# Graph attention over edges followed by a routed six-expert feed-forward layer

A Trainium2 kernel in raw Bass, and a series of changes to it. Each change is traced through the code, then its result is given.

The kernel projects the nodes into attention features, walks the edges in 444 steps of 512 edges, and then runs a router and six experts over blocks of 896 nodes. In an edge step the vector engine builds one-hot tiles, running maxima and weighted messages, the tensor engine sums them per node window in `bank[6]` or `bank[7]`, and the scalar engine copies and scales. Each engine runs its own instruction stream, software-pipelined so that step `k` also finishes work of steps `k - 1` and `k - 2`; `iterate` peels the first and last steps, and `on(off)` switches off the parts whose step does not exist. Ring buffers have six slots, and the eight PSUM banks are reused, some of them by parity. Every order between engines comes from semaphores; in the step and block loops the counts grow with the step or block number.

## The inputs

The reference program's inputs, by name, type and shape:

~~~text
x: float32 [6250, 256]
src: int32 [200000]
dst: int32 [200000]
L0_gnn_W: float32 [256, 256]
L0_gnn_att_src: float32 [4, 64]
L0_gnn_att_dst: float32 [4, 64]
L0_gnn_bias: float32 [256]
L0_ffn_router_w1: float32 [256, 128]
L0_ffn_router_b1: float32 [128]
L0_ffn_router_w2: float32 [128, 6]
L0_ffn_router_b2: float32 [6]
L0_ffn_expert_w1: float32 [6, 256, 256]
L0_ffn_expert_b1: float32 [6, 256]
L0_ffn_expert_w2: float32 [6, 256, 256]
L0_ffn_expert_b2: float32 [6, 256]
L0_ffn_expert_w3: float32 [6, 256, 256]
L0_ffn_expert_b3: float32 [6, 256]
~~~

## The kernel

This version passes the check below. Parts that the changes do not touch are left out, as marked.

~~~python
from contextlib import ExitStack
import concourse.bass as bass
from concourse import mybir
N_NODES, DIM, N_EDGES = 6250, 256, 200000
HEADS, HEAD_DIM = 4, 64
EXPERTS, ROUTER_H = 6, 128
SLOPE, LN_EPS, SUM_EPS = 0.2, 1e-5, 1e-16
P = 128
NW = -(-N_NODES // P)
LAST_ROWS = N_NODES - (NW - 1) * P
TILES = 4
GE = TILES * P
NG = -(-N_EDGES // GE)
UNROLL = 6
STEPS = -(-(NG + NW - 1) // UNROLL) * UNROLL
CHUNKS = 4
assert STEPS <= CHUNKS * P and NG <= CHUNKS * P
HC = HEAD_DIM + 1
ROW = HEADS * HC
BIG = 1.0e30
CAP = 1.0e18
PAD_DST = 1 << 20
BW = 7
NB = NW // BW
BN = BW * P
HALF = BN // 2
def block_parts(has_next):
    order = []
    for e in range(EXPERTS):
        if has_next and e >= 2:
            order.append((("sum", "norm", "turn", "route")[e - 2], None))
        if has_next or e + 1 < EXPERTS:
            order.append(("h1", e + 1))
        order.append(("h2", e))
        if e:
            order.append(("out", e - 1))
    return order + [("out", EXPERTS - 1)]
def gnn_moe_program(nc, x, src, dst, gat_w, att_src, att_dst, gat_bias, r_w1, r_b1, r_w2, r_b2,
                    e_w1, e_b1, e_w2, e_b2, e_w3, e_b3, out):
    f32, i32, bf16 = mybir.dt.float32, mybir.dt.int32, mybir.dt.bfloat16
    ALU, ACT, AX = mybir.AluOpType, mybir.ActivationFunctionType, mybir.AxisListType
    src_pad = nc.dram_tensor("src_pad", [NG + 1, GE], i32, kind="Internal").ap()
    dst_pad = nc.dram_tensor("dst_pad", [NG + 1, GE], i32, kind="Internal").ap()
    node_rows = nc.dram_tensor("node_rows", [NW * P, ROW], f32, kind="Internal").ap()
    flag_rows = nc.dram_tensor("flag_rows", [CHUNKS * P, TILES, HEADS, P], f32, kind="Internal").ap()
    window_list = nc.dram_tensor("window_list", [CHUNKS * P], i32, kind="Internal").ap()
    with ExitStack() as ctx:
        def sb(name, cols, dt=f32, parts=P):
            return ctx.enter_context(nc.sbuf_tensor(name, [parts, cols], dt))
        def sem(name):
            return ctx.enter_context(nc.semaphore(name))
        def sems(name, n):
            return [sem(f"{name}{i}") for i in range(n)]
        acc = sb("acc", NW * ROW)
        state = sb("state", NW * 8)
        parts3 = sb("parts3", NW * 24, bf16)
        ident = sb("ident", P)
        ident_b = sb("ident_b", P, bf16)
        iota_b = sb("iota_b", P, bf16)
        waug = sb("waug", 2 * (ROW + HEADS))
# ... lines 61 to 71 left out
        columns = column_data[:, :].rearrange("p (s c) -> p s c", c=3 * TILES)
        flag_ring = sb("flag_ring", UNROLL * P, parts=16)
        scan_ring = sb("scan_ring", UNROLL * P, parts=16)
        idx_ring = sb("idx_ring", UNROLL * TILES, i32)
        col_ring = sb("col_ring", UNROLL * 2 * TILES)
# ... lines 77 to 79 left out
        top_e = sb("top_e", HEADS)
        top_l = sb("top_l", HEADS)
        fall = sb("fall", UNROLL * HEADS)
        keep = sb("keep", UNROLL * HEADS)
# ... lines 84 to 88 left out
        def rows(u):
            return arena[:, rows_at + u * TILES * ROW:rows_at + (u + 1) * TILES * ROW]
        def onehot32(u):
            return arena[:, oh_at + u * TILES * P:oh_at + (u + 1) * TILES * P]
        def onehot(u):
            return arena[:, ohb_at + u * TILES * P // 2:ohb_at + (u + 1) * TILES * P // 2].bitcast(bf16)
        def onehot_t(u):
            return arena[:, oht_at + u * TILES * P // 2:oht_at + (u + 1) * TILES * P // 2].bitcast(bf16)
# ... lines 97 to 140 left out
        bank = [ctx.enter_context(nc.psum_tensor(f"bank{i}", [P, 512], f32)) for i in range(8)]
# ... lines 142 to 175 left out
        N_BOUNDS = 8
        N_WEIGHTS = 4 + 3 * EXPERTS + 3 + 1
        @block.sync
        def _(sp):
# ... lines 180 to 189 left out
            def load_x(b, to, done):
                last = P if b < NB - 1 else LAST_ROWS
                sp.dma_start(to[:, 0:(BW - 1) * DIM].rearrange("p (t d) -> p t d", d=DIM),
                             x[b * BN:b * BN + (BW - 1) * P, :].rearrange("(t p) d -> p t d", p=P)).then_inc(done, 16)
                sp.dma_start(to[0:last, (BW - 1) * DIM:BW * DIM],
                             x[b * BN + (BW - 1) * P:b * BN + (BW - 1) * P + last, :]).then_inc(done, 16)
            load_x(0, y[0], x_in[0])
            load_x(1, y[1], x_in[1])
            for k in range(2):
                o = k * (ROW + HEADS)
                sp.dma_start(waug[:, o:o + ROW].rearrange("p (h c) -> p h c", c=HC)[:, :, 0:HEAD_DIM],
                             gat_w[k * P:(k + 1) * P, :].rearrange("p (h c) -> p h c", c=HEAD_DIM)).then_inc(gat_in, 16)
            sp.dma_start(attb[:, 0:DIM], att_src.rearrange("h c -> (h c)").partition_broadcast(P)).then_inc(gat_in, 16)
            sp.dma_start(attb[:, DIM:2 * DIM], att_dst.rearrange("h c -> (h c)").partition_broadcast(P)).then_inc(gat_in, 16)
# ... lines 204 to 241 left out
            def load_flags(s, u):
                sp.dma_start(flag_ring[:, u * P:(u + 1) * P],
                             flag_rows[bass.ds(s, 1), :, :, :].rearrange("s j h e -> (s j h) e")).then_inc(flags_in[u], 16)
            for s in range(UNROLL):
                load_flags(s, s)
# ... lines 247 to 265 left out
        def _(pool):
            pool.memset(pads[0:1, 0:GE], 0).then_inc(pads_set, 1)
            pool.memset(pads[0:1, GE:2 * GE], PAD_DST).then_inc(pads_set, 1)
            pool.memset(ident[:, :], 0.0).then_inc(const_step, 1)
            pool.memset(ident_b[:, :], 0.0).then_inc(const_step, 1)
            pool.memset(tri, 1.0).then_inc(const_step, 1)
            pool.wait_ge(const_step, 3)
# ... lines 273 to 277 left out
            pool.iota(iota_b[:, :], [[1, P]], base=0, channel_multiplier=0,
                      allow_small_or_imprecise_dtypes=True).then_inc(consts, 1)
            pool.iota(iota_step, [[1, CHUNKS * P]], base=1, channel_multiplier=0,
                      allow_small_or_imprecise_dtypes=True).then_inc(consts, 1)
            pool.iota(step_no, [[P, CHUNKS]], base=1, channel_multiplier=1,
                      allow_small_or_imprecise_dtypes=True).then_inc(consts, 1)
            pool.iota(rev[:, :], [[0, BW], [-1, EXPERTS]], base=EXPERTS, channel_multiplier=0,
                      allow_small_or_imprecise_dtypes=True).then_inc(consts, 1)
            pool.memset(ones, 1.0).then_inc(consts, 1)
            pool.memset(eps[:, :], LN_EPS).then_inc(consts, 1)
            pool.wait_ge(groups_set, 1)
            for q in range(CHUNKS):
                for to, table in ((dst_i, dst_pad), (src_i, src_pad)):
                    pool.indirect_dma_start(to[:, q * GE:(q + 1) * GE], None, table,
                                            bass.IndirectOffsetOnAxis(ap=group_no[:, q:q + 1], axis=0)).then_inc(group_rows_in, 16)
            pool.wait_ge(node_rows_out, 16 * NB)
            def gather(u):
                for j in range(TILES):
                    pool.indirect_dma_start(rows(u)[:, j * ROW:(j + 1) * ROW], None, node_rows,
                                            bass.IndirectOffsetOnAxis(ap=idx_ring[:, u * TILES + j:u * TILES + j + 1], axis=0)
                                            ).then_inc(rows_in[u], 16)
# ... lines 299 to 307 left out
        FIRST_IT, LAST_IT = 2, STEPS // UNROLL - 1
        def iterate(eng, body):
            for k in range(-1, FIRST_IT * UNROLL):
                body(k // UNROLL, k % UNROLL, lambda off: 0 <= k + off < STEPS)
            with eng.Fori(FIRST_IT, LAST_IT) as it:
                for u in range(UNROLL):
                    body(it, u, lambda off: True)
            for k in range(LAST_IT * UNROLL, STEPS + 2):
                body(k // UNROLL, k % UNROLL, lambda off: 0 <= k + off < STEPS)
        def iterate_blocks(eng, run):
            with eng.Fori(0, NB // 2) as it:
                for par in range(2):
                    run(it * 2 + par, par, True)
            run(NB - 1, (NB - 1) % 2, False)
        @block.scalar
        def _(act):
            act.wait_ge(consts, 9)
            def p1_std_of(b):
                act.wait_ge(p1_var, BW * (b + 1))
                act.activation(std[b % 2][:, :].unsqueeze(2), mv3[b % 2][:, :].rearrange("p (t two) -> p t two", two=2)[:, :, 1:2],
                               ACT.Sqrt, bias=eps[:, 0:1]).then_inc(p1_std, 1)
# ... lines 329 to 348 left out
            def stage_columns(it, u):
                at = columns[:, bass.ds(it * UNROLL + u, 1), :]
                act.activation(idx_ring[:, u * TILES:(u + 1) * TILES], at[:, :, 2 * TILES:3 * TILES].rearrange("p s c -> p (s c)"),
                               ACT.Copy).then_inc(idx_ready, 1)
                act.activation(col_ring[:, u * 8:u * 8 + 8], at[:, :, 0:2 * TILES].rearrange("p s c -> p (s c)"),
                               ACT.Copy).then_inc(cols_set, 1)
# ... lines 355 to 357 left out
            def window_of(it, u):
                return act.value_load(windows[0:1, bass.ds(it * UNROLL + u, 1)], min_val=0, max_val=NW - 1)
            def act_iter(it, u, on):
                k = it * UNROLL + u
                v = (u - 1) % UNROLL
# ... lines 363 to 365 left out
                if on(-2):
# ... lines 367 to 369 left out
                    if on(-3):
                        act.wait_ge(added, k - 2)
                    act.nop(nofuse=True)
                    for h in range(HEADS):
# ... lines 374 to 385 left out
                if on(1):
                    n = (u + 1) % UNROLL
                    act.wait_ge(onehot_set, k + 2)
                    act.activation(onehot32(n), onehot(n), ACT.Copy).then_inc(onehot32_set, 1)
                    act.wait_ge(oht_ps, k + 2)
                    act.activation(onehot_t(n), bank[n % 2][:, :].bitcast(bf16)[:, 0:TILES * P], ACT.Copy).then_inc(oht_set, 1)
                    w = seen[n] = window_of(it + (u + 1) // UNROLL, n)
                    act.activation(part_ring[:, n * 24:(n + 1) * 24], parts3[:, bass.ds(w * 24, 24)], ACT.Copy).then_inc(parts_set, 1)
            iterate(act, act_iter)
            act.wait_ge(weights_in, 16 * N_WEIGHTS)
            act.wait_ge(added, STEPS)
            def front_act(b, par, piece):
                if piece == "norm":
# ... lines 399 to 413 left out
                elif piece == "route":
# ... lines 415 to 417 left out
                    act.activation(rt[:, 7 * 42 + 7:7 * 42 + 14], rt[:, 7 * 42:7 * 42 + 7], ACT.Exp).then_inc(p3_e2_out, 1)
            def hidden_act(s, par, e, layer):
                to, bias, ready, done = ((h1t[par], eb1, h1_ps, h1_set), (h2t[par], eb2, h2_ps, h2_set))[layer]
                for m in range(2):
                    for half in range(2):
                        i = 2 * m + half
                        act.wait_ge(ready, s * 4 + (i + 1))
                        act.activation(to[:, m * BN + half * HALF:m * BN + (half + 1) * HALF], bank[i][:, 0:HALF],
                                       ACT.Relu, bias=bias[:, 2 * e + m:2 * e + m + 1]).then_inc(done, 1)
# ... lines 427 to 430 left out
            def act_block(b, par, has_next):
                for kind, e in block_parts(has_next):
                    if kind in ("sum", "norm", "turn", "route"):
                        front_act(b + 1, 1 - par, kind)
                    elif kind == "h1":
                        hidden_act(b * EXPERTS + e, e % 2, e % EXPERTS, 0)
                    elif kind == "h2":
                        hidden_act(b * EXPERTS + e, e % 2, e, 1)
            iterate_blocks(act, act_block)
        @block.tensor
        def _(pe):
            pe.wait_ge(consts, 9)
            def p1_turn(t):
                pe.wait_ge(p1_xn, t + 1)
                if t >= 2:
                    pe.wait_ge(p1_xt, t - 1)
                b, i = t // BW, t % BW
                for kk in range(2):
                    last = pe.transpose(bank[t % 2][:, kk * P:(kk + 1) * P], xn0[b % 2][:, i * DIM + kk * P:i * DIM + (kk + 1) * P], ident[:, :])
                last.then_inc(p1_xt_ps, 1)
            def p1_project(t):
                s = t % 2
                pe.wait_ge(p1_xt, t + 1)
                if t >= 2:
                    pe.wait_ge(p1_ad, t - 1)
                for kk in range(2):
                    last = pe.matmul(bank[2 + s][:, 0:ROW + HEADS], xnt0[:, s * DIM + kk * P:s * DIM + (kk + 1) * P],
                                     waug[:, kk * (ROW + HEADS):(kk + 1) * (ROW + HEADS)], start=(kk == 0), stop=(kk == 1))
                last.then_inc(p1_h, 1)
            p1_turn(0)
            pe.wait_ge(waug_set, 1)
            for t in range(NW):
# ... lines 463 to 465 left out
                if t == 0:
                    pe.wait_ge(before_set, 1)
                    pe.matmul(bank[6][:, 0:CHUNKS], tri, width[:, :, 1:2].rearrange("p c o -> p (c o)"), start=True, stop=False)
                    pe.matmul(bank[6][:, 0:CHUNKS], ones, shifted, start=False, stop=True).then_inc(cum_ps, 1)
                    pe.wait_ge(before_set, 2)
                    for q in range(CHUNKS):
                        for c in range(CHUNKS):
                            last = pe.matmul(bank[7][:, 2 * q:2 * q + 2], before[:, c * 512 + q * P:c * 512 + (q + 1) * P],
                                             width[:, c, :], start=(c == 0), stop=(c == CHUNKS - 1))
                    last.then_inc(found_ps, 1)
            pe.wait_ge(least_turn, 1)
            pe.transpose(bank[6][0:HEADS, 0:P], least[:, 0:HEADS], ident[:, :]).then_inc(least_ps, 1)
            pe.wait_ge(least_row, 1)
            pe.matmul(bank[7][:, 0:HEADS], ones[0:HEADS, :], least[0:HEADS, 8:12], start=True, stop=True).then_inc(least_all, 1)
            pe.wait_ge(sched_set, 1)
            n = 0
            for q in range(CHUNKS):
                for of in (rel_q, end_q, src_f):
                    if n >= 2:
                        pe.wait_ge(col_copied, n - 1)
                    for j in range(TILES):
                        last = pe.transpose(bank[4 + n % 2][:, j * P:(j + 1) * P], of[:, q * GE + j * P:q * GE + (j + 1) * P], ident[:, :])
                    last.then_inc(col_ps, 1)
                    n += 1
            def pe_iter(it, u, on):
                k = it * UNROLL + u
                v = (u - 1) % UNROLL
                def sum_rows(tiles):
                    for j in tiles:
                        last = pe.matmul(bank[6 + v % 2][:, 0:ROW], onehot32(v)[:, j * P:(j + 1) * P],
                                         rows(v)[:, j * ROW:(j + 1) * ROW], start=(j == 0), stop=(j == TILES - 1))
                    return last
                if on(0):
                    pe.wait_ge(scanned, k + 1)
                    pe.nop(nofuse=True)
                    pe.transpose(bank[3][:, 0:16], scan_ring[:, u * P:(u + 1) * P], ident[0:16, 0:16]).then_inc(scan_ps, 1)
                if on(1):
                    n = (u + 1) % UNROLL
                    pe.wait_ge(onehot_set, k + 2)
                    if on(-1):
                        pe.wait_ge(oht_set, k)
                    for j in range(TILES):
                        last = pe.transpose(bank[n % 2][:, :].bitcast(bf16)[:, j * P:(j + 1) * P], onehot(n)[:, j * P:(j + 1) * P], ident_b[:, :])
                    last.then_inc(oht_ps, 1)
                if on(0):
                    pe.wait_ge(seg_set, k + 1)
                    for j in range(TILES):
                        last = pe.matmul(bank[4][:, j * 4:j * 4 + 4], onehot(u)[:, j * P:(j + 1) * P],
                                         seg_ring[:, u * 16 + j * 4:u * 16 + j * 4 + 4], start=True, stop=True)
                    last.then_inc(px_ps, 1)
                if on(-1):
                    pe.wait_ge(onehot32_set, k)
                    pe.wait_ge(msg_set, k)
                    sum_rows(range(0, TILES // 2))
                if on(0):
                    pe.wait_ge(oht_set, k + 1)
                    pe.wait_ge(newmax_set, k + 1)
                    for j in range(TILES):
                        for part in range(3):
                            last = pe.matmul(bank[5][:, j * 8:j * 8 + 8], onehot_t(u)[:, j * P:(j + 1) * P],
                                             part_ring[:, u * 24 + part * 8:u * 24 + part * 8 + 8],
                                             start=(part == 0), stop=(part == 2))
                    last.then_inc(ex_ps, 1)
                if on(1):
                    n = (u + 1) % UNROLL
                    pe.wait_ge(rows_in[n], (it + (u + 1) // UNROLL + 1) * (16 * TILES))
                    scores = rows(n).rearrange("p (r c) -> p r c", c=HC)[:, :, HEAD_DIM:HC].rearrange("p r o -> p (r o)")
                    pe.transpose(bank[2][0:16, 0:P], scores, ident[:, :]).then_inc(score_ps, 1)
                if on(-1):
                    sum_rows(range(TILES // 2, TILES)).then_inc(agg_ps, 1)
            iterate(pe, pe_iter)
            pe.wait_ge(weights_in, 16 * N_WEIGHTS)
            def front_pe(b, par, piece):
                if piece != "turn":
                    return
                pe.wait_ge(p3_yn, b + 1)
                for g in range(4):
                    nt = 2 if g < 3 else 1
                    if g >= 2:
                        pe.wait_ge(p3_yt, b * 4 + (g - 1))
                    for i in range(nt):
                        t = 2 * g + i
                        for kk in range(2):
                            last = pe.transpose(bank[6 + g % 2][:, (2 * i + kk) * P:(2 * i + kk + 1) * P],
                                                yn[:, t * DIM + kk * P:t * DIM + (kk + 1) * P], ident[:, :])
                    last.then_inc(p3_yt_ps, 1)
                pe.wait_ge(p3_yt, b * 4 + 4)
                for half in range(2):
                    for kk in range(2):
                        last = pe.matmul(bank[6 + half][:, 0:HALF], rw1[:, kk * ROUTER_H:(kk + 1) * ROUTER_H],
                                         ynt[par][:, kk * BN + half * HALF:kk * BN + (half + 1) * HALF],
                                         start=(kk == 0), stop=(kk == 1))
                    last.then_inc(p3_rh_ps, 1)
                pe.wait_ge(p3_rh, b * 2 + 2)
                for t in range(BW):
                    last = pe.matmul(bank[6][:, t * EXPERTS:(t + 1) * EXPERTS], rht[:, t * P:(t + 1) * P], rw2[:, :],
                                     start=True, stop=True)
                last.then_inc(p3_lg_ps, 1)
            def hidden_pe(s, par, e, ypar, layer, before):
                frm = ynt[ypar] if layer == 0 else h1t[par]
                w, done = ((ew1, h1_ps), (ew2, h2_ps))[layer]
                if layer == 1:
                    pe.wait_ge(h1_set, s * 4 + 4)
                for m in range(2):
                    for half in range(2):
                        i = 2 * m + half
                        if before == "h2 of s-2":
                            pe.wait_ge(h2_set, s * 4 + (i - 3))
                        elif before == "h1 of s+1":
                            pe.wait_ge(h1_set, s * 4 + (i + 5))
                        elif before == "h2 of s-1":
                            pe.wait_ge(h2_set, s * 4 + (i + 1))
                        for kk in range(2):
                            last = pe.matmul(bank[i][:, 0:HALF], w[:, e * 512 + kk * 256 + m * P:e * 512 + kk * 256 + (m + 1) * P],
                                             frm[:, kk * BN + half * HALF:kk * BN + (half + 1) * HALF],
                                             start=(kk == 0), stop=(kk == 1))
                        last.then_inc(done, 1)
            def out_pe(s, par, e):
                pe.wait_ge(h2_set, s * 4 + 8)
                for t in range(BW):
                    pe.wait_ge(o_used, s * BW + (t + 1))
                    for kk in range(2):
                        last = pe.matmul(bank[4 + (e + t) % 2][:, 0:DIM], h2t[par][:, kk * BN + t * P:kk * BN + (t + 1) * P],
                                         ew3[:, e * 512 + kk * 256:e * 512 + (kk + 1) * 256], start=(kk == 0), stop=(kk == 1))
                    last.then_inc(o_ps, 1)
            front_pe(0, 0, "turn")
            hidden_pe(0, 0, 0, 0, 0, None)
            pe.wait_ge(h1_set, 4)
            def pe_block(b, par, has_next):
                for kind, e in block_parts(has_next):
                    if kind in ("sum", "norm", "turn", "route"):
                        front_pe(b + 1, 1 - par, kind)
                    elif kind == "h1":
                        hidden_pe(b * EXPERTS + e, e % 2, e % EXPERTS, par if e < EXPERTS else 1 - par, 0, "h2 of s-2")
                    elif kind == "h2":
                        hidden_pe(b * EXPERTS + e, e % 2, e, par, 1,
                                  "h1 of s+1" if has_next or e + 1 < EXPERTS else "h2 of s-1")
                    else:
                        out_pe(b * EXPERTS + e, e % 2, e)
            iterate_blocks(pe, pe_block)
        @block.vector
        def _(dve):
            links = [0]
            def link(ins):
                links[0] += 1
                ins.then_inc(dve_link, 1)
                dve.wait_ge(dve_link, links[0])
            def p1_norm(b):
                xb, mv, n0 = y[b % 2], mv3[b % 2], b * BW
                dve.wait_ge(x_in[b % 2], 32 * (b // 2 + 1))
                if b >= 2:
                    dve.wait_ge(p1_h, n0 - BW)
                for i in range(BW):
                    dve.bn_stats(stats3[:, i * 6:(i + 1) * 6], xb[:, i * DIM:(i + 1) * DIM]).then_inc(p1_stats, 1)
                for i in range(BW):
                    dve.wait_ge(p1_stats, n0 + i + 1)
                    dve.bn_aggr(mv[:, 2 * i:2 * i + 2], stats3[:, i * 6:(i + 1) * 6]).then_inc(p1_var, 1)
            def p1_apply(b):
                xb, mv, n0 = y[b % 2], mv3[b % 2], b * BW
                dve.wait_ge(p1_std, b + 1)
                dve.reciprocal(rstd[b % 2][:, :], std[b % 2][:, :]).then_inc(p1_rstd, 1)
                dve.wait_ge(p1_rstd, b + 1)
                for i in range(BW):
                    dve.tensor_scalar(xn0[b % 2][:, i * DIM:(i + 1) * DIM], xb[:, i * DIM:(i + 1) * DIM],
                                      mv[:, 2 * i:2 * i + 1], rstd[b % 2][:, i:i + 1], ALU.subtract, ALU.mult).then_inc(p1_xn, 1)
            def p1_take(t):
                s = t % 2
                dve.wait_ge(p1_h, t + 1)
                dve.tensor_copy(acc[:, t * ROW:(t + 1) * ROW], bank[2 + s][:, 0:ROW]).then_inc(p1_acc, 1)
                dve.tensor_copy(state[:, t * 8 + 4:t * 8 + 8], bank[2 + s][:, ROW:ROW + HEADS]).then_inc(p1_ad, 1)
            link(dve.memset(ints[:, 3:4], 0))
            link(dve.memset(ints[:, 7:8], P * 1000))
# ... lines 638 to 680 left out
            dve.wait_ge(p1_ad, NW)
            dve.tensor_reduce(least[:, 0:HEADS].unsqueeze(2), score_all.rearrange("p t h -> p h t"), AX.X, ALU.min).then_inc(least_turn, 1)
            dve.wait_ge(least_ps, 1)
            link(dve.tensor_reduce(least[0:HEADS, 4:5], bank[6][0:HEADS, 0:P], AX.X, ALU.min))
            dve.tensor_scalar(least[0:HEADS, 8:12], ident[0:HEADS, 0:HEADS], least[0:HEADS, 4:5], None, ALU.mult).then_inc(least_row, 1)
            dve.wait_ge(least_all, 1)
            link(dve.tensor_copy(least[:, 12:16], bank[7][:, 0:HEADS]))
# ... lines 688 to 721 left out
            link(dve.memset(end3[:, :, P - 1:P], 1.0))
            link(dve.tensor_single_scalar(change[:, 0:CHUNKS * GE], change[:, 0:CHUNKS * GE], -BIG, ALU.mult))
            link(dve.tensor_copy(src_f, src_i))
            dve.memset(small[:, 63:64], 0.0).then_inc(sched_set, 1)
            dve.wait_ge(self_weight, 1)
            dve.wait_ge(node_rows_out, 16 * NB)
            parts_all = acc[:, :].rearrange("p (r c) -> p r c", c=HC)
            link(dve.tensor_copy(parts_all[:, :, HEAD_DIM:HC], ad_rest[:, NW * HEADS:2 * NW * HEADS].unsqueeze(2)))
            link(dve.tensor_tensor(parts_all[:, :, 0:HEAD_DIM], parts_all[:, :, 0:HEAD_DIM],
                                   parts_all[:, :, HEAD_DIM:HC].to_broadcast([P, NW * HEADS, HEAD_DIM]), ALU.mult))
            dve.wait_ge(windows_in, 16)
            dve.wait_ge(col_copied, 3 * CHUNKS)
            dve.wait_ge(flags_out, 16 * CHUNKS * HEADS)
            wreg = {}
            def window_of(it, u):
                return dve.value_load(windows[0:1, bass.ds(it * UNROLL + u, 1)], min_val=0, max_val=NW - 1)
            def dve_iter(it, u, on):
                k = it * UNROLL + u
                v = (u - 1) % UNROLL
                scores = rows(v).rearrange("p (j h c) -> p j h c", h=HEADS, c=HC)[:, :, :, HEAD_DIM:HC].rearrange("p j h o -> p j (h o)")
                ex = bank[5][:, 0:32].rearrange("p (j c) -> p j c", c=8)
                def one_hot(tiles):
                    n = (u + 1) % UNROLL
                    for j in tiles:
                        last = dve.tensor_scalar(onehot(n)[:, j * P:(j + 1) * P], iota_b[:, :], col_ring[:, n * 8 + j:n * 8 + j + 1],
                                                 None, ALU.is_equal)
                    return last
                if on(0):
                    dve.wait_ge(flags_in[u], (it + 1) * 16)
                    dve.wait_ge(score_ps, k + 1)
                    dve.tensor_tensor_scan(scan_ring[:, u * P:(u + 1) * P], flag_ring[:, u * P:(u + 1) * P],
                                           bank[2][0:16, 0:P], -BIG, ALU.add, ALU.max).then_inc(scanned, 1)
                if on(-1):
                    dve.wait_ge(ex_ps, k)
                    dve.tensor_tensor(zsum[:, :].rearrange("p (j h) -> p j h", h=HEADS), scores, ex[:, :, 0:4], ALU.add).then_inc(zsum_set, 1)
                if on(1):
                    dve.wait_ge(cols_set, k + 2)
                    one_hot((0, 1))
                if on(-1):
                    dve.wait_ge(zsum_set, k)
                    dve.scalar_tensor_tensor(zlr[:, :], zsum[:, :], SLOPE, zsum[:, :], ALU.mult, ALU.max).then_inc(zlr_set, 1)
                if on(1):
                    one_hot((2,))
                if on(-1):
                    dve.wait_ge(zlr_set, k)
                    dve.tensor_tensor(zexp[:, v * 16:v * 16 + 16].rearrange("p (j h) -> p j h", h=HEADS),
                                      zlr[:, :].rearrange("p (j h) -> p j h", h=HEADS), ex[:, :, 4:8], ALU.subtract).then_inc(z_set, 1)
                if on(1):
                    one_hot((3,)).then_inc(onehot_set, 1)
                if on(0):
                    dve.wait_ge(scan_ps, k + 1)
                    dve.tensor_tensor(seg_ring[:, u * 16:u * 16 + 16].rearrange("p (j h) -> p j h", h=HEADS),
                                      bank[3][:, 0:16].rearrange("p (j h) -> p j h", h=HEADS),
                                      col_ring[:, u * 8 + 4:u * 8 + 8].unsqueeze(2).to_broadcast([P, TILES, HEADS]),
                                      ALU.mult).then_inc(seg_set, 1)
                if on(-1):
                    dve.wait_ge(wexp_set, k)
                    parts = rows(v).rearrange("p (r c) -> p r c", c=HC)
                    weight = wexp[:, v * 16:v * 16 + 16].unsqueeze(2)
                    dve.tensor_single_scalar(parts[:, :, HEAD_DIM:HC], weight, CAP, ALU.min).then_inc(w_set, 1)
                    dve.scalar_tensor_tensor(parts[:, :, 0:HEAD_DIM], weight.to_broadcast([P, 16, HEAD_DIM]), CAP,
                                             parts[:, :, 0:HEAD_DIM], ALU.min, ALU.mult).then_inc(msg_set, 1)
                if on(0):
                    w = wreg[u] = window_of(it, u)
                    new = part_ring[:, u * 24 + 4:u * 24 + 8]
                    dve.wait_ge(px_ps, k + 1)
                    dve.tensor_reduce(top[:, :].unsqueeze(2), bank[4][:, 0:16].rearrange("p (j h) -> p h j", h=HEADS), AX.X, ALU.max).then_inc(top_set, 1)
                    dve.wait_ge(top_set, k + 1)
                    dve.tensor_tensor(top_e[:, :], top[:, :], state[:, bass.ds(w * 8 + 4, 4)], ALU.add).then_inc(tope_set, 1)
                    dve.wait_ge(tope_set, k + 1)
                    dve.scalar_tensor_tensor(top_l[:, :], top_e[:, :], SLOPE, top_e[:, :], ALU.mult, ALU.max).then_inc(lr_set, 1)
                    dve.wait_ge(parts_set, k + 1)
                    if on(-1):
                        dve.wait_ge(max_stored, k)
                    dve.wait_ge(lr_set, k + 1)
                    dve.tensor_tensor(new, top_l[:, :], state[:, bass.ds(w * 8, 4)], ALU.max).then_inc(newmax_set, 1)
                if on(-2):
                    u2 = (u - 2) % UNROLL
                    w2 = window_of(it + (u - 2) // UNROLL, u2) if u < 2 else wreg[u2]
                    here = acc[:, bass.ds(w2 * ROW, ROW)]
                    dve.wait_ge(scaled, k - 1)
                    dve.wait_ge(agg_ps, k - 1)
                    dve.tensor_tensor(here, here, bank[6 + u2 % 2][:, 0:ROW], ALU.add).then_inc(added, 1)
                if on(0):
                    dve.wait_ge(newmax_set, k + 1)
                    dve.tensor_tensor(fall[:, u * HEADS:(u + 1) * HEADS], state[:, bass.ds(w * 8, 4)], new, ALU.subtract).then_inc(fall_set, 1)
                    dve.wait_ge(fall_set, k + 1)
                    dve.nop(nofuse=True)
                    dve.tensor_copy(state[:, bass.ds(w * 8, 4)], new).then_inc(max_stored, 1)
            iterate(dve, dve_iter)
            dve.wait_ge(weights_in, 16 * N_WEIGHTS)
            dve.wait_ge(added, STEPS)
            class Serial:
                per_block, n, base = 0, 0, 0
            def begin(b):
                Serial.n, Serial.base = 0, b * Serial.per_block
            def plink(ins):
                Serial.n += 1
                ins.then_inc(p3_y, 1)
                dve.wait_ge(p3_y, Serial.base + Serial.n)
            T = [rt[:, i * 42:(i + 1) * 42] for i in range(12)]
            C = [T[i].rearrange("p (t e) -> p t e", e=EXPERTS) for i in range(12)]
            REV = rev[:, :].rearrange("p (t e) -> p t e", e=EXPERTS)
            def one(i):
                return rt[:, 10 * 42 + i * 7:10 * 42 + (i + 1) * 7].unsqueeze(2)
            def wide(i):
                return one(i).to_broadcast([P, BW, EXPERTS])
            def front_dve(b, par, piece):
                yb, mv = y[par], mv3[par]
                if piece == "sum":
                    begin(b)
                    dve.wait_ge(xblk_in[par], (b + (2 - par)) * 16)
                    ab = acc[:, bass.ds(b * (BW * ROW), BW * ROW)].rearrange("p (r c) -> p r c", c=HC)
                    plink(dve.tensor_scalar_add(rsum28[:, :].unsqueeze(2), ab[:, :, HEAD_DIM:HC], SUM_EPS))
                    plink(dve.reciprocal(rsum28[:, :], rsum28[:, :]))
                    plink(dve.tensor_tensor(yb[:, :].rearrange("p (r c) -> p r c", c=HEAD_DIM), ab[:, :, 0:HEAD_DIM],
                                            rsum28[:, :].unsqueeze(2).to_broadcast([P, BW * HEADS, HEAD_DIM]), ALU.mult))
                    plink(dve.tensor_tensor(yb[:, :].rearrange("p (t d) -> p t d", d=DIM), yb[:, :].rearrange("p (t d) -> p t d", d=DIM),
                                            gbias[:, :].unsqueeze(1).to_broadcast([P, BW, DIM]), ALU.add))
                    plink(dve.tensor_tensor(yb[:, :], yb[:, :], xblk[par][:, :], ALU.add))
                elif piece == "norm":
                    for t in range(BW):
                        dve.bn_stats(stats3[:, t * 6:(t + 1) * 6], yb[:, t * DIM:(t + 1) * DIM]).then_inc(p3_stats, 1)
                    for t in range(BW):
                        dve.wait_ge(p3_stats, b * BW + (t + 1))
                        dve.nop(nofuse=True)
                        dve.bn_aggr(mv[:, 2 * t:2 * t + 2], stats3[:, t * 6:(t + 1) * 6]).then_inc(p3_var, 1)
                    dve.wait_ge(p3_std, b + 1)
                    dve.reciprocal(rstd[par][:, :], std[par][:, :]).then_inc(p3_rstd, 1)
                    dve.wait_ge(p3_rstd, b + 1)
                    for t in range(BW):
                        ins = dve.tensor_scalar(yn[:, t * DIM:(t + 1) * DIM], yb[:, t * DIM:(t + 1) * DIM], mv[:, 2 * t:2 * t + 1],
                                                rstd[par][:, t:t + 1], ALU.subtract, ALU.mult)
                    ins.then_inc(p3_yn, 1)
                elif piece == "route":
                    dve.wait_ge(p3_lg_ps, b + 1)
                    plink(dve.tensor_tensor(C[2], bank[6][:, 0:42].rearrange("p (t e) -> p t e", e=EXPERTS),
                                            rb2[:, :].unsqueeze(1).to_broadcast([P, BW, EXPERTS]), ALU.add))
                    plink(dve.tensor_reduce(one(0), C[2], AX.X, ALU.max))
                    dve.tensor_tensor(C[0], C[2], wide(0), ALU.subtract).then_inc(p3_ex_in, 1)
                    dve.wait_ge(p3_ex_out, b + 1)
                    plink(dve.tensor_reduce(one(1), C[1], AX.X, ALU.add))
                    plink(dve.reciprocal(one(2), one(1)))
                    plink(dve.tensor_tensor(C[3], C[1], wide(2), ALU.mult))
                    for r in range(2):
                        prob, hot = C[3 + r], C[5 + r]
                        plink(dve.tensor_reduce(one(3 + r), prob, AX.X, ALU.max))
                        plink(dve.tensor_tensor(C[8], prob, wide(3 + r), ALU.is_equal))
                        plink(dve.tensor_tensor(C[8], C[8], REV, ALU.mult))
                        plink(dve.tensor_reduce(one(5), C[8], AX.X, ALU.max))
                        plink(dve.tensor_tensor(hot, REV, wide(5), ALU.is_equal))
                        if r == 0:
# ... lines 874 to 883 left out
            def out_dve(s, par, e):
                yb = y[par]
                for t in range(BW):
                    part, g = yb[:, t * DIM:(t + 1) * DIM], gate[par][:, t * EXPERTS + e:t * EXPERTS + e + 1]
                    if e > 0:
                        dve.wait_ge(o_used, s * BW + (t - BW + 3))
                    dve.scalar_tensor_tensor(part, eb3[:, e * DIM:(e + 1) * DIM], g, part, ALU.mult, ALU.add).then_inc(b3_used, 1)
                for t in range(BW):
                    part, g = yb[:, t * DIM:(t + 1) * DIM], gate[par][:, t * EXPERTS + e:t * EXPERTS + e + 1]
                    dve.wait_ge(b3_used, s * BW + (t + 1))
                    dve.wait_ge(o_ps, s * BW + (t + 1))
                    dve.scalar_tensor_tensor(part, bank[4 + (e + t) % 2][:, 0:DIM], g, part, ALU.mult, ALU.add).then_inc(o_used, 1)
                if e == EXPERTS - 1:
                    dve.wait_ge(o_used, s * BW + (BW + 2))
# ... lines 898 to 902 left out
            def dve_block(b, par, has_next):
                for kind, e in block_parts(has_next):
                    if kind in ("sum", "norm", "turn", "route"):
                        front_dve(b + 1, 1 - par, kind)
                    elif kind == "out":
                        out_dve(b * EXPERTS + e, par, e)
            iterate_blocks(dve, dve_block)
_INS = ["x", "src", "dst", "L0_gnn_W", "L0_gnn_att_src", "L0_gnn_att_dst", "L0_gnn_bias", "L0_ffn_router_w1",
        "L0_ffn_router_b1", "L0_ffn_router_w2", "L0_ffn_router_b2", "L0_ffn_expert_w1", "L0_ffn_expert_b1",
        "L0_ffn_expert_w2", "L0_ffn_expert_b2", "L0_ffn_expert_w3", "L0_ffn_expert_b3"]
def kernel(**inputs):
# ... lines 914 to 919 left out
    for name in _INS:
        a = _np.ascontiguousarray(inputs[name])
        arrays[f"in_{name}"] = a
        args.append(nc.dram_tensor(f"in_{name}", a.shape, _mybir.dt.from_np(a.dtype), kind="ExternalInput").ap())
    args.append(nc.dram_tensor("out_dram", (N_NODES, DIM), _mybir.dt.float32, kind="ExternalOutput").ap())
# ... lines 925 to 928 left out
~~~

## The check

Each version is built for the chip and then run in the instruction-level simulator with its race detector on. The run must end, and the outputs must be finite and agree with the reference within bounds. A version can fail by a data race (a PSUM bank conflict among them), a semaphore race, a deadlock, NaN or inf, wrong values, a read of memory that it has not written, or a refusal by the build. The simulator fills memory that was never written with NaN and refuses most reads of bytes that still belong to an earlier tile.

## Change 1, to the kernel above

This one passes the check and is taken as given; a later change starts from it.

~~~diff
--- before.py
+++ after.py
@@ -12,6 +12,7 @@
 GE = TILES * P
 NG = -(-N_EDGES // GE)
 UNROLL = 6
+FILL = 2
 STEPS = -(-(NG + NW - 1) // UNROLL) * UNROLL
 CHUNKS = 4
 assert STEPS <= CHUNKS * P and NG <= CHUNKS * P
@@ -514,8 +515,12 @@
                                          seg_ring[:, u * 16 + j * 4:u * 16 + j * 4 + 4], start=True, stop=True)
                     last.then_inc(px_ps, 1)
                 if on(-1):
+                    if on(-3):
+                        pe.wait_ge(added, k - 2)
+                    for _ in range(FILL):
+                        pe.matmul(bank[6 + v % 2][:, 0:512], ident_b[:, :], onehot(u)[:, 0:512], start=True, stop=True)
                     pe.wait_ge(onehot32_set, k)
-                    pe.wait_ge(msg_set, k)
+                    pe.wait_ge(msg_set, (k - 1) * TILES + 2)
                     sum_rows(range(0, TILES // 2))
                 if on(0):
                     pe.wait_ge(oht_set, k + 1)
@@ -532,6 +537,7 @@
                     scores = rows(n).rearrange("p (r c) -> p r c", c=HC)[:, :, HEAD_DIM:HC].rearrange("p r o -> p (r o)")
                     pe.transpose(bank[2][0:16, 0:P], scores, ident[:, :]).then_inc(score_ps, 1)
                 if on(-1):
+                    pe.wait_ge(msg_set, k * TILES)
                     sum_rows(range(TILES // 2, TILES)).then_inc(agg_ps, 1)
             iterate(pe, pe_iter)
             pe.wait_ge(weights_in, 16 * N_WEIGHTS)
@@ -779,22 +785,26 @@
                     parts = rows(v).rearrange("p (r c) -> p r c", c=HC)
                     weight = wexp[:, v * 16:v * 16 + 16].unsqueeze(2)
                     dve.tensor_single_scalar(parts[:, :, HEAD_DIM:HC], weight, CAP, ALU.min).then_inc(w_set, 1)
-                    dve.scalar_tensor_tensor(parts[:, :, 0:HEAD_DIM], weight.to_broadcast([P, 16, HEAD_DIM]), CAP,
-                                             parts[:, :, 0:HEAD_DIM], ALU.min, ALU.mult).then_inc(msg_set, 1)
+                def weigh(j):
+                    if on(-1):
+                        r = slice(j * HEADS, (j + 1) * HEADS)
+                        dve.scalar_tensor_tensor(parts[:, r, 0:HEAD_DIM], weight[:, r, :].to_broadcast([P, HEADS, HEAD_DIM]), CAP,
+                                                 parts[:, r, 0:HEAD_DIM], ALU.min, ALU.mult).then_inc(msg_set, 1)
+                weigh(0)
+                weigh(1)
                 if on(0):
                     w = wreg[u] = window_of(it, u)
                     new = part_ring[:, u * 24 + 4:u * 24 + 8]
                     dve.wait_ge(px_ps, k + 1)
                     dve.tensor_reduce(top[:, :].unsqueeze(2), bank[4][:, 0:16].rearrange("p (j h) -> p h j", h=HEADS), AX.X, ALU.max).then_inc(top_set, 1)
+                weigh(2)
+                if on(0):
                     dve.wait_ge(top_set, k + 1)
                     dve.tensor_tensor(top_e[:, :], top[:, :], state[:, bass.ds(w * 8 + 4, 4)], ALU.add).then_inc(tope_set, 1)
+                weigh(3)
+                if on(0):
                     dve.wait_ge(tope_set, k + 1)
                     dve.scalar_tensor_tensor(top_l[:, :], top_e[:, :], SLOPE, top_e[:, :], ALU.mult, ALU.max).then_inc(lr_set, 1)
-                    dve.wait_ge(parts_set, k + 1)
-                    if on(-1):
-                        dve.wait_ge(max_stored, k)
-                    dve.wait_ge(lr_set, k + 1)
-                    dve.tensor_tensor(new, top_l[:, :], state[:, bass.ds(w * 8, 4)], ALU.max).then_inc(newmax_set, 1)
                 if on(-2):
                     u2 = (u - 2) % UNROLL
                     w2 = window_of(it + (u - 2) // UNROLL, u2) if u < 2 else wreg[u2]
@@ -803,6 +813,11 @@
                     dve.wait_ge(agg_ps, k - 1)
                     dve.tensor_tensor(here, here, bank[6 + u2 % 2][:, 0:ROW], ALU.add).then_inc(added, 1)
                 if on(0):
+                    dve.wait_ge(parts_set, k + 1)
+                    if on(-1):
+                        dve.wait_ge(max_stored, k)
+                    dve.wait_ge(lr_set, k + 1)
+                    dve.tensor_tensor(new, top_l[:, :], state[:, bass.ds(w * 8, 4)], ALU.max).then_inc(newmax_set, 1)
                     dve.wait_ge(newmax_set, k + 1)
                     dve.tensor_tensor(fall[:, u * HEADS:(u + 1) * HEADS], state[:, bass.ds(w * 8, 4)], new, ALU.subtract).then_inc(fall_set, 1)
                     dve.wait_ge(fall_set, k + 1)
~~~

## Change 2, to the kernel above

~~~diff
--- before.py
+++ after.py
@@ -12,6 +12,7 @@
 GE = TILES * P
 NG = -(-N_EDGES // GE)
 UNROLL = 6
+FILL = 3
 STEPS = -(-(NG + NW - 1) // UNROLL) * UNROLL
 CHUNKS = 4
 assert STEPS <= CHUNKS * P and NG <= CHUNKS * P
@@ -514,6 +515,10 @@
                                          seg_ring[:, u * 16 + j * 4:u * 16 + j * 4 + 4], start=True, stop=True)
                     last.then_inc(px_ps, 1)
                 if on(-1):
+                    if on(-3):
+                        pe.wait_ge(added, k - 2)
+                    for _ in range(FILL):
+                        pe.matmul(bank[6 + v % 2][:, 0:512], ident_b[:, :], onehot(u)[:, 0:512], start=True, stop=True)
                     pe.wait_ge(onehot32_set, k)
                     pe.wait_ge(msg_set, k)
                     sum_rows(range(0, TILES // 2))
~~~

Three filler matmuls into `bank[6 + v % 2]` are placed before the first half of `sum_rows`, behind a wait on `added`. Two things are to be checked: whether `added` at `k - 2` means that the vector engine has finished reading that bank, and whether `onehot(u)` holds written, settled data whenever the filler reads it, the last step included.

`UNROLL` is 6, so `v % 2` is the parity of `k - 1`, and the bank was last filled for step `k - 3`. The vector engine reads it in its step `k - 1`, in the instruction that carries `.then_inc(added, 1)`. The first such add runs in step 2, so step `k - 1` brings the count to `k - 2`, and that value means the read is complete. Steps 1 and 2 skip the wait because no edge step has filled their bank; the printed earlier vector reads of banks 6 and 7 precede the `scanned` increment that the tensor engine has awaited.

Vector step `k - 1` writes `onehot(u)`, all 512 columns, and the tensor engine waits in its own step `k - 1` for `onehot_set` at `k + 1`. The slot is rewritten in vector step `k + 5`, behind `score_ps` at `k + 6` from tensor step `k + 4`, and matmuls complete in program order.

In the last filler step, 444, `u` is 0. Slot 0 holds step 438's tiles, since `on(1)` is false in vector step 443, so the data is written and settled.

Verdict: it passes the check.

Result: the version passed the check.

## Change 3, to the kernel above

~~~diff
--- before.py
+++ after.py
@@ -12,6 +12,7 @@
 GE = TILES * P
 NG = -(-N_EDGES // GE)
 UNROLL = 6
+FILL = 2
 STEPS = -(-(NG + NW - 1) // UNROLL) * UNROLL
 CHUNKS = 4
 assert STEPS <= CHUNKS * P and NG <= CHUNKS * P
@@ -514,6 +515,8 @@
                                          seg_ring[:, u * 16 + j * 4:u * 16 + j * 4 + 4], start=True, stop=True)
                     last.then_inc(px_ps, 1)
                 if on(-1):
+                    for _ in range(FILL):
+                        pe.matmul(bank[6 + v % 2][:, 0:512], ident_b[:, :], onehot(u)[:, 0:512], start=True, stop=True)
                     pe.wait_ge(onehot32_set, k)
                     pe.wait_ge(msg_set, k)
                     sum_rows(range(0, TILES // 2))
~~~

Two filler matmuls into `bank[6 + v % 2]` are placed before the waits on `onehot32_set` and `msg_set`, with no wait of their own. Two things are to be checked: whether `seg_set` orders them after the vector engine's read of that bank where `on(0)` holds, and whether an earlier tensor-engine wait does so in the drain step where `on(0)` is false.

For steps 1 to 443 `on(0)` holds, and `pe.wait_ge(seg_set, k + 1)` precedes the fillers. That increment belongs to vector step `k`. The read of the same bank is the `added` instruction of vector step `k - 1`, which stands earlier on the strict FIFO vector queue, so these fillers follow the read.

`NG` is 391 and `NW` is 49, so `STEPS` is 444 and the drain reaches `k` = 444. There `on(0)` and `on(1)` are false, and the fillers are the first thing the tensor engine issues in that step. `u` is 0, `v` is 5, and they write `bank[7]`.

The vector engine reads `bank[7]` in its step 443, where `u2` is 3. The furthest point of that queue the tensor engine has awaited is `newmax_set` at 444 in step 443, and the vector engine issues that instruction just before its `added` instruction. The waits on `onehot32_set` and `msg_set` at 444 stand behind the fillers. Filler write and vector read of `bank[7]` are therefore unordered: a data race.

Verdict: it fails with a data race.

Result: the version failed with a data race.

~~~text
PsumBankConflict: PSUM bank conflict (core 0): PE WRITE(bank7) and the earlier DVE READ(bank7) both use PSUM bank 7, partitions 0-31, and nothing orders them: the earlier instruction is DVE instruction #8301 and engine PE is only synchronized with DVE instructions through #8300. Two engines may not access one 2048-byte PSUM bank within the same 32-partition quadrant at the same time, reads included and whether or not their bytes overlap (here partitions 0-127 on DVE and 0-127 on PE): the bank is one single-ported RAM per partition and the hardware does not arbitrate. On trn2 the NEFF runs to completion and NRT reports TRAINIUM_NC_ERROR_TYPE_PSUM_COLLISION (NRT_EXEC_COMPLETED_WITH_ERR, code 1004), a colliding read can return corrupted data and a colliding Activation or DVE write is mostly dropped; measured for every pairing of a PE write, an Activation read or write and a DVE read or write in one block, clean across quadrants and across banks. Order the two with a semaphore wait, or put them on different banks. (neuron-cc's scheduler fences such pairs, in a pass concourse does not run; Tile serializes the accesses to each PSUM bank.)
[cut]
~~~

## Change 4, on top of change 1

~~~diff
--- before.py
+++ after.py
@@ -537,7 +537,6 @@
                     scores = rows(n).rearrange("p (r c) -> p r c", c=HC)[:, :, HEAD_DIM:HC].rearrange("p r o -> p (r o)")
                     pe.transpose(bank[2][0:16, 0:P], scores, ident[:, :]).then_inc(score_ps, 1)
                 if on(-1):
-                    pe.wait_ge(msg_set, k * TILES)
                     sum_rows(range(TILES // 2, TILES)).then_inc(agg_ps, 1)
             iterate(pe, pe_iter)
             pe.wait_ge(weights_in, 16 * N_WEIGHTS)
~~~

The tensor engine's wait for `msg_set` at `k * TILES`, ahead of the second half of `sum_rows`, is removed. Two things are to be checked: whether the wait on `newmax_set` puts `weigh(2)` and `weigh(3)` before that half where `on(0)` holds, and whether a remaining wait does so in the drain step where `on(0)` is false.

In the version it starts from, vector step `k` issues `weigh(2)` and `weigh(3)` before the instruction that raises `newmax_set` to `k + 1`. Where `on(0)` holds, the tensor engine passes `pe.wait_ge(newmax_set, k + 1)` between the two halves of `sum_rows`. The vector queue is a strict FIFO, so in steps 1 to 443 all four products precede the second half.

`STEPS` is 444, and in the drain step `k` = 444 `on(0)` is false while `on(-1)` holds. The `newmax_set` wait is gone with its block, and `on(1)` is false as well. What remains is `added` at 442, `onehot32_set` at 444 and `msg_set` at `443 * TILES + 2`, which is 1774.

Count 1774 is `weigh(1)` of vector step 444. `weigh(2)` and `weigh(3)` make 1775 and 1776, and no tensor-engine wait asks for either. `sum_rows(range(TILES // 2, TILES))` reads tile 2 of `rows(5)` while `weigh(2)` may still be writing it in place: a data race on `arena`.

Verdict: it fails with a data race.

Result: the version failed with a data race.

~~~text
RaceCondition: Single-core race (core 0)
READ(arena) without proper synchronization with prior op WRITE(arena) which is DVE instruction #9639, but this READ is only synchronized with DVE instructions through #9638.
Prior Instruction I-7987 : DVE TensorScalarPtr out=[dt.float32@arena_set+5720:[[12384, 128], [65, 4], [1, 64]]] in=[dt.float32@wexp_set+88:[[96, 128], [1, 4], [0, 64]], 1000000000000000000, dt.float32@arena_set+5720:[[12384, 128], [65, 4], [1, 64]]] op0=AluOpType.min reverse0=False op1=AluOpType.mult reverse1=False apply_transpose=False is_tensor_scalar_addr=False is_scalar_tensor_tensor=True is_tensor_tensor_scan=False negate_second_output=False  update:S[msg_set]++1
[cut]
~~~
